# A change to a kernel

A Trainium2 kernel in Tile. Each change is traced through the code before it is run; then its result is given, and at the end why.

## The inputs

From the reference program:

~~~python
kernel_name = 'mk_adj_preln_d2_adj_512_87f22c'
def setup_inputs(seed: int = 0):
    np.random.seed(seed)
    _w = jnp.asarray
    def _rec_inputs():
        import jax
        import jax.numpy as jnp
        _gk = jax.random.key(seed)
        x = -0.0002928 + 1 * jax.random.normal(jax.random.fold_in(_gk, 1), (64, 256, 512), jnp.float32)
        _w = (1.0 + jnp.arange(256, dtype=jnp.float32)) ** -0.5
        _w = _w / _w.mean()
        _pij = jnp.clip(0.015625 * _w[:, None] * _w[None, :], 0.0, 1.0)
        _a = jax.random.uniform(jax.random.fold_in(_gk, 2), (64, 256, 256)) < _pij
        adj = _a
        return x, adj
    x, adj = _rec_inputs()
    def _L0_gnn_setup():
        import jax, jax.numpy as jnp
        import numpy as np
        QUERY_DIM = 512
        HEADS = 4
        DIM_HEAD = 64
        INNER = HEADS * DIM_HEAD
        B, N = (4, 2048)
        key = jax.random.key(seed)
        ks = jax.random.split(key, 6)
        s = 1.0 / np.sqrt(QUERY_DIM)
        x = jax.random.normal(ks[0], (B, N, QUERY_DIM), dtype=jnp.float32)
        adjacency_mask = jax.random.randint(ks[1], (B, N, N), 0, 2) > 0
        Wq = jax.random.normal(ks[2], (QUERY_DIM, INNER), dtype=jnp.float32) * s
        Wk = jax.random.normal(ks[3], (QUERY_DIM, INNER), dtype=jnp.float32) * s
        Wv = jax.random.normal(ks[4], (QUERY_DIM, INNER), dtype=jnp.float32) * s
        Wo = jax.random.normal(ks[5], (INNER, QUERY_DIM), dtype=jnp.float32) * (1.0 / np.sqrt(INNER))
        bo = jnp.zeros((QUERY_DIM,), dtype=jnp.float32)
        return {'x': x, 'adjacency_mask': adjacency_mask, 'Wq': Wq, 'Wk': Wk, 'Wv': Wv, 'Wo': Wo, 'bo': bo}
    _L0_gnn_all = _L0_gnn_setup()
    _L0_gnn_in = {k: v for k, v in _L0_gnn_all.items() if k in ('Wq', 'Wk', 'Wv', 'Wo', 'bo', )}
    del _L0_gnn_all
    def _L1_gnn_setup():
        import jax, jax.numpy as jnp
        import numpy as np
        EMB = 512
        HEADS = 8
        HEAD_DIM = 64
        INNER = HEADS * HEAD_DIM
        B, S = (2, 2048)
        SCALE = HEAD_DIM ** (-0.5)
        MIN_SCORE = -1000000000.0
        LN_EPS = 1e-05
        key = jax.random.key(seed)
        ks = jax.random.split(key, 6)
        x = jax.random.normal(ks[0], (B, S, EMB), dtype=jnp.float32)
        graph_mask = jax.random.uniform(ks[1], (B, S, S)) < 0.05
        gamma = jnp.ones((EMB,), jnp.float32)
        beta = jnp.zeros((EMB,), jnp.float32)
        w_qkv = jax.random.normal(ks[2], (3 * INNER, EMB), jnp.float32) * EMB ** (-0.5)
        w_out = jax.random.normal(ks[3], (EMB, INNER), jnp.float32) * INNER ** (-0.5)
        b_out = jnp.zeros((EMB,), jnp.float32)
        return {'x': x, 'graph_mask': graph_mask, 'gamma': gamma, 'beta': beta, 'w_qkv': w_qkv, 'w_out': w_out, 'b_out': b_out}
    _L1_gnn_all = _L1_gnn_setup()
    _L1_gnn_in = {k: v for k, v in _L1_gnn_all.items() if k in ('gamma', 'beta', 'w_qkv', 'w_out', 'b_out', )}
    del _L1_gnn_all
    return {
        "x": x,
        "adj": adj,
        "L0_gnn_Wq": _L0_gnn_in["Wq"],
        "L0_gnn_Wk": _L0_gnn_in["Wk"],
        "L0_gnn_Wv": _L0_gnn_in["Wv"],
        "L0_gnn_Wo": _L0_gnn_in["Wo"],
        "L0_gnn_bo": _L0_gnn_in["bo"],
        "L1_gnn_gamma": _L1_gnn_in["gamma"],
        "L1_gnn_beta": _L1_gnn_in["beta"],
        "L1_gnn_w_qkv": _L1_gnn_in["w_qkv"],
        "L1_gnn_w_out": _L1_gnn_in["w_out"],
        "L1_gnn_b_out": _L1_gnn_in["b_out"],
    }
~~~

## The kernel

This version passes the check below. Parts that the changes do not touch are left out, as marked.

~~~python
from contextlib import ExitStack
import concourse.bass as bass
import concourse.tile as tile
from concourse import mybir
from concourse.masks import make_identity
from concourse._compat import with_exitstack
FP = mybir.dt.float32
BF = mybir.dt.bfloat16
U8 = mybir.dt.uint8
I32 = mybir.dt.int32
AF = mybir.ActivationFunctionType
ALU = mybir.AluOpType
EPS = 1e-5
BIG = 1e30
SMAX = 3e38
LIMIT = 1e20
@with_exitstack
def general_path(
    ctx: ExitStack,
    tc: tile.TileContext,
    x: bass.AP,
    adj: bass.AP,
# ... lines 23 to 33 left out
):
    nc = tc.nc
    P = 128
    B, N, D = x.shape
    DH = 64
    G = 2
    NIC = N // P
    NT = G * NIC
    T = G * N
    NC = D // P
    I0 = wq.shape[1]
    I1 = w_out.shape[1]
    PR0, PR1 = I0 // P, I1 // P
    SCALE = DH ** -0.5
    const = ctx.enter_context(tc.tile_pool(name="gconst", bufs=1))
    io = ctx.enter_context(tc.tile_pool(name="gio", bufs=1))
    act = ctx.enter_context(tc.tile_pool(name="gact", bufs=1))
    sm = ctx.enter_context(tc.tile_pool(name="gsm", bufs=2))
    stat = ctx.enter_context(tc.tile_pool(name="gstat", bufs=2))
    ps_sc = ctx.enter_context(tc.tile_pool(name="gps_sc", bufs=3, space=bass.MemoryType.PSUM))
    ps_pt = ctx.enter_context(tc.tile_pool(name="gps_pt", bufs=2, space=bass.MemoryType.PSUM))
    ps_mm = ctx.enter_context(tc.tile_pool(name="gps_mm", bufs=3, space=bass.MemoryType.PSUM))
    ident = const.tile([P, P], FP, name="ident")
    make_identity(nc, ident)
    offdiag = const.tile([P, NIC, N], FP, name="offdiag")
# ... lines 59 to 63 left out
    mhalf = const.tile([P, NT], FP, name="mhalf")
    nc.gpsimd.memset(mhalf, -0.5)
    wqkv0 = const.tile([P, NC, 3, I0], FP, name="wqkv0")
    for k, w in enumerate((wq, wk, wv)):
        nc.scalar.dma_start(wqkv0[:, :, k, :], w.rearrange("(c p) o -> p c o", p=P))
    wo0 = const.tile([P, PR0, D], FP, name="wo0")
    nc.scalar.dma_start(wo0, wo.rearrange("(c p) o -> p c o", p=P))
    def row(v, name):
        t = const.tile([P, D], FP, name=name)
        nc.scalar.dma_start(t, bass.AP(tensor=v.tensor, offset=v.offset, ap=[[0, P], [1, D]]))
        return t
    bo_b = row(bo, "bo_b")
    bout_b = row(b_out, "bout_b")
    gb = const.tile([P, 2, NC], FP, name="gb")
    wqkv1 = const.tile([P, NC, 3 * I1], FP, name="wqkv1")
    wo1 = const.tile([P, PR1, D], FP, name="wo1")
    def late_weights():
        gbr = const.tile([2 * NC, P], FP, name="gbr")
        nc.scalar.dma_start(gbr[:NC], gamma.rearrange("(c p) -> c p", p=P))
        nc.scalar.dma_start(gbr[NC:], beta.rearrange("(c p) -> c p", p=P))
        pg = ps_mm.tile([P, 2, NC], FP, name="mm")
        nc.tensor.transpose(pg.rearrange("p a c -> p (a c)"), gbr, ident[:2 * NC, :2 * NC])
        nc.vector.tensor_copy(gb, pg)
        for src, dst in ((w_qkv, wqkv1), (w_out, wo1)):
            rows, nin = src.shape[0] // P, src.shape[1] // P
            for r0 in range(0, rows, 4):
                wr = act.tile([P, 4, src.shape[1]], FP, name="wr", tag=("h1", "oT1")[r0 // 4 % 2])
                nc.scalar.dma_start(wr, src[r0 * P:(r0 + 4) * P].rearrange("(r p) i -> p r i", p=P))
                for c in range(nin):
                    pw = ps_mm.tile([P, 4 * P], FP, name="mm")
# ... lines 94 to 98 left out
    def moments(src, name):
        mv = stat.tile([P, NT, 2], FP, name=name)
        for t in range(NT):
            bs = stat.tile([P, 6], FP, name="bs")
            nc.vector.bn_stats(bs, src[:, t, :])
            nc.vector.bn_aggr(mv[:, t, :], bs)
        return mv
    def rsqrt(var, name):
        r = stat.tile([P, NT], FP, name=name)
        nc.gpsimd.tensor_tensor(r, var, mhalf, ALU.pow)
        return r
    def center_scale(dst, src, mv, r):
        for t in range(NT):
            nc.vector.tensor_scalar(
                dst[:, t, :], src[:, t, :], mv[:, t, 0:1], r[:, t:t + 1],
                op0=ALU.subtract, op1=ALU.mult,
            )
    def transposed(h, name, evacuate):
        hT = act.tile([P, NC, T], FP, name=name)
        for c in range(NC):
            ph = ps_mm.tile([P, T], FP, name="mm")
            for t in range(NT):
                nc.tensor.transpose(ph[:, t * P:(t + 1) * P], h[:, t, c * P:(c + 1) * P], ident)
            evacuate(hT[:, c, :], ph, c)
        return hT
    def project(hT, w, inner, lyr):
        pairs = inner // P
        qT = act.tile([P, pairs, T], FP, name=f"qT{lyr}")
        kT = act.tile([P, pairs, T], FP, name=f"kT{lyr}")
        v = act.tile([P, NT, inner], FP, name=f"v{lyr}")
        for pr in range(pairs):
            for k, dst in ((0, qT), (1, kT)):
                pp = ps_mm.tile([P, T], FP, name="mm")
# ... lines 132 to 137 left out
        for t in range(NT):
            pv = ps_mm.tile([P, T], FP, name="mm")
# ... lines 140 to 146 left out
    def probs(qT, kT, neg, g, pr):
        sc = [ps_sc.tile([P, NIC, N], FP, name="sc") for _ in range(2)]
# ... lines 149 to 156 left out
        pm = sm.tile([P, 2, NIC, N], FP, name="pm")
        st = stat.tile([P, 3, 2, NIC], FP, name="st")
# ... lines 159 to 176 left out
    def weigh(pm, v, oT, g, pr):
        pT = sm.tile([P, 2, NIC, N], FP, name="pT")
        for e in range(2):
            pp = ps_pt.tile([P, NIC, N], FP, name="pt")
# ... lines 181 to 186 left out
        po = ps_mm.tile([P, T], FP, name="mm")
# ... lines 188 to 195 left out
    def attend(qkv, neg, pairs, lyr):
        qT, kT, v = qkv
        oT = act.tile([P, pairs, T], FP, name=f"oT{lyr}")
# ... lines 199 to 208 left out
    def combine(oT, w, pairs, res):
        for t in range(NT):
            po = ps_mm.tile([P, T], FP, name="mm")
            for pr in range(pairs):
                nc.tensor.matmul(
                    po[:, :D], oT[:, pr, t * P:(t + 1) * P], w[:, pr, :],
                    start=(pr == 0), stop=(pr == pairs - 1),
                )
            nc.vector.tensor_tensor(res[:, t, :], po[:, :D], res[:, t, :], ALU.add)
    def prepare(xt, ad):
        n0 = io.tile([P, NT, N], FP, name="n0")
        nc.gpsimd.tensor_scalar(n0, ad, -1.0, BIG, op0=ALU.add, op1=ALU.mult)
        n1 = io.tile([P, NT, N], FP, name="n1")
# ... lines 222 to 226 left out
        ve = stat.tile([P, NT], FP, name="ve0")
        nc.vector.tensor_scalar(ve, mv[:, :, 1], EPS, None, op0=ALU.add)
        h = act.tile([P, NT, D], FP, name="h0")
# ... lines 230 to 232 left out
        hT = transposed(
            h, "hT0", lambda d, p, c: nc.scalar.activation(d, p, AF.Relu)
        )
        qkv = project(hT, lambda c, k: wqkv0[:, c, k, :], I0, 0)
        return n0, n1, qkv
    def layer1_front(x1):
        mv = moments(x1, "mv1")
        ge = act.tile([P, NT, D], FP, name="h1")
# ... lines 241 to 245 left out
        ve = stat.tile([P, NT], FP, name="ve1")
# ... lines 247 to 252 left out
    def layer1_project(ge):
        hT = transposed(
            ge, "hT1",
            lambda d, p, c: nc.vector.tensor_scalar(
                d, p, gb[:, 0, c:c + 1], gb[:, 1, c:c + 1], op0=ALU.mult, op1=ALU.add
            ),
        )
        return project(hT, lambda c, k: wqkv1[:, c, k * I1:(k + 1) * I1], I1, 1)
    late_weights()
    with tc.For_i(0, B, G) as first:
        graphs = bass.ds(first, G)
        xt = io.tile([P, NT, D], FP, name="xt")
        nc.sync.dma_start(xt, x[graphs].rearrange("g (t p) d -> p (g t) d", p=P))
        ad = io.tile([P, NT, N], U8, name="ad")
        nc.sync.dma_start(ad, adj[graphs].rearrange("g (t p) j -> p (g t) j", p=P))
        n0, n1, qkv0 = prepare(xt, ad)
        oT0 = attend(qkv0, n0, PR0, 0)
        combine(oT0, wo0, PR0, xt)
        qkv1 = layer1_project(layer1_front(xt))
        oT1 = attend(qkv1, n1, PR1, 1)
# ... lines 273 to 293 left out
):
    nc = tc.nc
    P = 128
    B, N, D = x.shape
    DH = 64
    G = 2
    NSTEP = B // G
    NIC = N // P
    NT = G * NIC
    T = G * N
    NC = D // P
    I0 = wq.shape[1]
    I1 = w_out.shape[1]
    PR0, PR1 = I0 // P, I1 // P
    SCALE = DH ** -0.5
    const = ctx.enter_context(tc.tile_pool(name="const", bufs=1))
    io = ctx.enter_context(tc.tile_pool(name="io", bufs=2))
    act = ctx.enter_context(tc.tile_pool(name="act", bufs=1))
    sm = ctx.enter_context(tc.tile_pool(name="sm", bufs=2))
    stat = ctx.enter_context(tc.tile_pool(name="stat", bufs=4))
    dram = ctx.enter_context(tc.tile_pool(name="dram", bufs=2, space=bass.MemoryType.DRAM))
    ps_sc = ctx.enter_context(tc.tile_pool(name="ps_sc", bufs=4, space=bass.MemoryType.PSUM))
    ps_mm = ctx.enter_context(tc.tile_pool(name="ps_mm", bufs=1, space=bass.MemoryType.PSUM))
    ctx.enter_context(tc.manual_schedule(engines={mybir.EngineType.PE, mybir.EngineType.DVE, mybir.EngineType.Activation, mybir.EngineType.Pool}))
    banks, held = ["m0", "m1", "m2", "m3"], set()
    def mm_tile(shape, dt=FP, hold=False):
        tag = next(b for b in banks if b not in held)
        banks.remove(tag)
        banks.append(tag)
        if hold:
            held.add(tag)
        return ps_mm.tile(shape, dt, name="mm", tag=tag)
    identb = const.tile([P, P], BF, name="identb")
    nc.vector.tensor_copy(identb, ident)
    offdiag = const.tile([P, G, P], BF, name="offdiag")
    for g in range(G):
        nc.vector.tensor_scalar(offdiag[:, g, :], ident, -1.0, 1.0, op0=ALU.mult, op1=ALU.add)
    ones = const.tile([P, 32], FP, name="ones")
    nc.vector.memset(ones, 1.0)
    mhalf = const.tile([P, NT], FP, name="mhalf")
    nc.gpsimd.memset(mhalf, -0.5)
    NB = 7
    A_OF = {(0, 0): 0, (0, 1): 1, (1, 0): 2, (1, 1): 3}
    B_OF = ((0, 8, 7), (1, 3, 1))
    PRODUCT = {1: (0, 0), 2: (1, 1), 3: (6, 2), 4: (3, 6), 5: (2, 3), 6: (4, 4), 7: (5, 5)}
    def weight_sum(eng, w, i):
        n, a, b, op = (
            (5, 0, 2, ALU.subtract), (2, 2, 3, ALU.add), (4, 2, 0, ALU.subtract), (6, 1, 4, ALU.subtract),
        )[i]
        eng.tensor_tensor(w[:, n], w[:, a], w[:, b], op)
    def act_sums0(b, eng=nc.gpsimd):
        eng.tensor_tensor(b[:, 3], b[:, 7], b[:, 0], ALU.subtract)
    def act_sums1(b, eng=nc.gpsimd):
        eng.tensor_tensor(b[:, 4], b[:, 2], b[:, 3], ALU.subtract)
        eng.tensor_tensor(b[:, 5], b[:, 2], b[:, 7], ALU.subtract)
        eng.tensor_tensor(b[:, 6], b[:, 1], b[:, 4], ALU.subtract)
    H0, H1, HD = I0 // 2, I1 // 2, D // 2
    HC, HP1 = NC // 2, PR1 // 2
    wqk0 = const.tile([P, NB, HC, 2, H0], FP, name="wqk0")
    wv0 = const.tile([P, NC, I0], FP, name="wv0")
    wo0 = const.tile([P, PR0, D], FP, name="wo0")
    wqkv1 = const.tile([P, NB, HC, 3, H1], FP, name="wqkv1")
    wo1 = const.tile([P, NB, HP1, HD], FP, name="wo1")
    bo_b = const.tile([P, D], FP, name="bo_b")
    bout_b = const.tile([P, D], FP, name="bout_b")
    gb = const.tile([P, 2, NC], FP, name="gb")
    def first_weights():
        for i in range(2):
            for k, w in enumerate((wq, wk)):
                nc.sync.dma_start(
                    wqk0[:, 2 * i:2 * i + 2, :, k, :].rearrange("p j c o -> p (j c) o"),
                    w[:, i * H0:(i + 1) * H0].rearrange("(c p) o -> p c o", p=P),
                )
        nc.scalar.dma_start(wv0, wv.rearrange("(c p) o -> p c o", p=P))
        nc.scalar.dma_start(wo0, wo.rearrange("(c p) o -> p c o", p=P))
        for v, t in ((bo, bo_b), (b_out, bout_b)):
            nc.scalar.dma_start(t, bass.AP(tensor=v.tensor, offset=v.offset, ap=[[0, P], [1, D]]))
        gbr = sm.tile([2 * NC, P], FP, name="gbr", tag="inv", bufs=1)
        nc.scalar.dma_start(gbr[:NC], gamma.rearrange("(c p) -> c p", p=P))
        nc.scalar.dma_start(gbr[NC:], beta.rearrange("(c p) -> c p", p=P))
        return gbr
    def gamma_beta(gbr):
        pg = mm_tile([P, 2, NC])
        nc.tensor.transpose(pg.rearrange("p a c -> p (a c)"), gbr, ident[:2 * NC, :2 * NC])
        nc.vector.tensor_copy(gb, pg)
    def weight_loads():
        pair = act.tile([P, 2, 4, D], FP, name="wr", tag="oT1")
        blocks = [
            pair[:, 0], pair[:, 1],
            act.tile([P, 4, D], FP, name="wr", tag="v1"), io.tile([P, 4, D], FP, name="wr", tag="xt"),
        ]
        for n, wr in enumerate(blocks):
            src, r0 = (w_qkv, 4 * n) if n < 3 else (w_out, 0)
            nc.scalar.dma_start(wr, src[r0 * P:(r0 + 4) * P].rearrange("(r p) i -> p r i", p=P))
        return blocks
    def weight_block(wr, n, c):
        pw = mm_tile([P, 4 * P])
        for r in range(4):
            nc.tensor.transpose(pw[:, r * P:(r + 1) * P], wr[:, r, c * P:(c + 1) * P], ident)
        for i in range(2):
            blk = A_OF[i, c // HC]
            dst = wqkv1[:, blk, c % HC, n, :] if n < 3 else wo1[:, blk, c % HC, :]
            copy = nc.vector.tensor_copy if i == 0 and c % 2 == 0 else nc.scalar.copy
            copy(dst, pw[:, i * H1:(i + 1) * H1])
    S = [dict() for _ in range(NSTEP)]
    def load_h(s):
        h = act.tile([P, NT, D], FP, name="h")
        src = x[s * G:(s + 1) * G].rearrange("g (t p) d -> p (g t) d", p=P)
        if s == 0:
            for t in range(NT):
                nc.sync.dma_start(h[:, t, :], src[:, t, :])
        else:
            nc.sync.dma_start(h, src)
        ad = io.tile([P, NT, N], U8, name="ad", bufs=1)
        nc.sync.dma_start(ad, adj[s * G:(s + 1) * G].rearrange("g (t p) j -> p (g t) j", p=P))
        S[s].update(h=h, ad=ad)
    def load_x(s):
        xt = io.tile([P, NT, D], FP, name="xt")
        nc.sync.dma_start(xt, x[s * G:(s + 1) * G].rearrange("g (t p) d -> p (g t) d", p=P))
        S[s]["xt"] = xt
    def first_bias(s):
        xt = S[s]["xt"]
        for t in range(NT):
            nc.gpsimd.tensor_tensor(xt[:, t, :], xt[:, t, :], bo_b, ALU.add)
    def adjacency_cast(s):
        S[s]["adb"] = act.tile([P, NT, N], BF, name="adb", tag="ab")
        nc.gpsimd.tensor_copy(S[s]["adb"], S[s]["ad"])
    def neighbours(s, g):
        st = S[s]
        if g == 0:
            st["any"] = stat.tile([P, NT], FP, name="any_of", bufs=2)
        rows = slice(g * NIC, (g + 1) * NIC)
        nc.vector.tensor_reduce(
            st["any"][:, rows], st["ad"][:, rows], axis=mybir.AxisListType.X, op=ALU.max
        )
    def spread_neighbours(s):
        row = dram.tile([NT, P], FP, name="row")
        nc.sync.dma_start(row.rearrange("t p -> p t"), S[s]["any"])
        ne = S[s]["ne"] = act.tile([P, T], FP, name="ne")
        nc.sync.dma_start(ne, bass.AP(tensor=row.tensor, offset=row.offset, ap=[[0, P], [1, T]]))
    def adjacency_turn(s):
        adb = S[s]["adb"]
        pa = mm_tile([P, NIC, G, N], BF)
        for g in range(G):
            for kc in range(NIC):
                for ic in range(NIC):
                    nc.tensor.transpose(
                        pa[:, kc, g, ic * P:(ic + 1) * P],
                        adb[:, g * NIC + ic, kc * P:(kc + 1) * P], identb,
                    )
        S[s]["adT"] = act.tile([P, NIC, G, N], BF, name="adT", tag="ab")
        nc.scalar.copy(S[s]["adT"], pa)
    def masks(s):
        st = S[s]
        adT = st["adT"]
        n1 = st["n1"] = act.tile([P, NIC, G, N], BF, name="n1", bufs=3)
        n0 = st["n0"] = act.tile([P, NIC, G, N], BF, name="n0")
        nc.gpsimd.tensor_scalar(n1, adT, -1.0, BIG, op0=ALU.add, op1=ALU.mult)
        for kc in range(NIC):
            nc.gpsimd.tensor_tensor(
                n0[:, kc].rearrange("p g n -> p (g n)"),
                n1[:, kc].rearrange("p g n -> p (g n)"), st["ne"], ALU.mult,
            )
        for kc in range(NIC):
            v = n1[:, kc, :, kc * P:(kc + 1) * P]
            nc.gpsimd.tensor_tensor(v, v, offdiag, ALU.mult)
    def moments(mv, src, t):
        bs = stat.tile([P, 6], FP, name="bs")
        nc.vector.bn_stats(bs, src[:, t, :])
        nc.vector.bn_aggr(mv[:, t, 0:2], bs)
    def row_scales(s, var):
        st = S[s]
        st["r"] = stat.tile([P, NT], FP, name="r", bufs=3)
        st["mr"] = stat.tile([P, NT], FP, name="mr", bufs=3)
        nc.gpsimd.tensor_tensor(st["r"], var, mhalf, ALU.pow)
        nc.gpsimd.tensor_scalar(
            st["mr"], st["mean"][:, :, 0], -1.0, 0.0, op0=ALU.mult, op1=ALU.add
        )
        nc.gpsimd.tensor_tensor(st["mr"], st["mr"], st["r"], ALU.mult)
    def scale_row(s, t):
        h, r, mr = S[s]["h"], S[s]["r"][:, t:t + 1], S[s]["mr"][:, t:t + 1]
        if s == 0 and t % 2:
            nc.vector.tensor_scalar(h[:, t, :], h[:, t, :], r, mr, op0=ALU.mult, op1=ALU.add)
        else:
            nc.scalar.activation(h[:, t, :], h[:, t, :], AF.Identity, bias=mr, scale=r)
    def norm0(s, t):
        st = S[s]
        if t == 0:
            st["mean"] = stat.tile([P, NT, 2], FP, name="mv0", bufs=2)
        moments(st["mean"], st["h"], t)
        if t == NT - 1:
            ve = stat.tile([P, NT], FP, name="ve0", bufs=2)
            nc.gpsimd.tensor_scalar(
                ve, st["mean"][:, :, 1], EPS, 1.0, op0=ALU.add, op1=ALU.mult
            )
            row_scales(s, ve)
    def norm1(s, t):
        st, x1 = S[s], S[s]["xt"]
        if t == 0:
            st["mv"] = stat.tile([P, NT, 3], FP, name="mv1", bufs=2)
            st["mean"] = stat.tile([P, NT, 2], FP, name="mg", bufs=2)
            st["h"] = act.tile([P, NT, D], FP, name="h")
        mv, h = st["mv"], st["h"]
        moments(mv, x1, t)
        nc.scalar.mul(mv[:, t, 2:3], mv[:, t, 0:1], -1.0)
        nc.scalar.activation(h[:, t, :], x1[:, t, :], AF.Relu, bias=mv[:, t, 2:3])
    def second_bias(s, t):
        x1 = S[s]["xt"]
        nc.gpsimd.tensor_tensor(x1[:, t, :], x1[:, t, :], bout_b, ALU.add)
    def norm1_rest(s, t):
        st = S[s]
        mv, mg, h = st["mv"], st["mean"], st["h"]
        moments(mg, h, t)
        if t == NT - 1:
            ve = stat.tile([P, NT], FP, name="ve1", bufs=2)
            nc.gpsimd.tensor_scalar(ve, mv[:, :, 1], EPS, EPS, op0=ALU.add, op1=ALU.mult)
            nc.gpsimd.tensor_tensor(ve, ve, mg[:, :, 1], ALU.add)
            row_scales(s, ve)
    def transpose_h(s, lyr, c):
        st = S[s]
        if c == 0:
            st["hT"] = act.tile([P, NB + 1, HC, N], FP, name="hT")
        ph = mm_tile([P, G, N])
        pv = ph.rearrange("p g n -> p (g n)")
        for t in range(NT):
            nc.tensor.transpose(pv[:, t * P:(t + 1) * P], st["h"][:, t, c * P:(c + 1) * P], ident)
        b0, b1, step = B_OF[c // HC]
        dst = st["hT"][:, b0:b1:step, c % HC, :]
        if lyr == 0:
            nc.scalar.activation(dst, ph, AF.Relu)
        else:
            nc.scalar.activation(
                dst, ph, AF.Identity, bias=gb[:, 1, c:c + 1], scale=gb[:, 0, c:c + 1]
            )
    def evacuate(n, bank, region):
        r11, r12, r21, r22 = region
        add = nc.vector.tensor_tensor
        if n == 1:
            nc.scalar.copy(r21, bank)
        elif n == 6:
            add(r21, bank, r21, ALU.add)
        elif n == 5:
            add(r22, bank, r21, ALU.add)
        elif n == 7:
            add(r22, bank, r22, ALU.add)
        elif n == 2:
            nc.scalar.copy(r11, bank)
        elif n == 3:
            add(r12, bank, r21, ALU.add)
        else:
            add(r21, bank, r21, ALU.add)
    def accumulate(n, bank, region, u, last):
        r11, r12, r21, r22 = region
        add = nc.vector.tensor_tensor
        if n == 1:
            nc.scalar.copy(u, bank)
        elif n == 6:
            add(u, bank, u, ALU.add)
        elif n in (5, 7):
            add(r22, bank, r22, ALU.add)
        elif n == 2:
            add(r11, bank, r11, ALU.add)
        elif n == 4:
            add(r21, bank, r21, ALU.add)
        else:
            add(r12, bank, r12, ALU.add)
        sums = SUM_U_LAST if last else SUM_U
        if n in sums:
            r = region[sums[n]]
            (nc.vector if last else nc.gpsimd).tensor_tensor(r, r, u, ALU.add)
    SUM_U = {7: 3, 3: 1, 4: 2}
    SUM_U_LAST = {6: 1, 7: 3, 4: 2}
    SHARED = {2: 1, 4: 7, 3: 5}
    def bank_of(st, key, n, width):
        if n not in SHARED:
            hold = n in SHARED.values()
            bank = mm_tile([P, 2, width], hold=hold)
            if hold:
                st[key, n] = bank, banks[-1]
            return bank, True
        bank, tag = st.pop((key, SHARED[n]))
        held.remove(tag)
        banks.remove(tag)
        banks.append(tag)
        return bank, False
    def project_qk(s, lyr, a, n):
        st = S[s]
        half, w = (PR0, PR1)[lyr] // 2, (wqk0, wqkv1)[lyr]
        if n == 1:
            for pr in (a, a + half):
                st["qk", lyr, pr] = sm.tile([P, 2, T], FP, name="qk", bufs=3)
        t0, t1 = st["qk", lyr, a], st["qk", lyr, a + half]
        bank, first = bank_of(st, ("qk", a), n, N)
        wa, ba = PRODUCT[n]
        for k in range(2):
            for c in range(HC):
                nc.tensor.matmul(
                    bank[:, k, :], w[:, wa, c, k, a * P:(a + 1) * P], st["hT"][:, ba, c, :],
                    start=first and (k, c) == (0, 0), stop=(k, c) == (1, HC - 1),
                    skip_group_check=True,
                )
        def rest():
            evacuate(n, bank, (t0[:, :, :N], t0[:, :, N:], t1[:, :, :N], t1[:, :, N:]))
            if lyr == 0 and n in (3, 4):
                t = t0 if n == 3 else t1
                nc.gpsimd.tensor_tensor(t[:, 0, :], t[:, 0, :], st["ne"], ALU.mult)
        return rest
    def token_rows(out_tile, width):
        return [
            out_tile[:, j * NIC:(j + 1) * NIC, i * width:(i + 1) * width]
            for i in range(2) for j in range(2)
        ]
    def project_v0(s, t):
        st = S[s]
        if t == 0:
            st["v0"] = act.tile([P, NT, I0], FP, name="v0")
        bank = mm_tile([P, I0])
        for c in range(NC):
# ... lines 612 to 616 left out
            )
        return lambda: nc.scalar.copy(st["v0"][:, t, :], bank)
    def project_v1(s, n):
        st = S[s]
        if n == 1:
            st["v1"] = act.tile([P, NT, I1], FP, name="v1")
        bank, first = bank_of(st, "v", n, H1)
        wa, ba = PRODUCT[n]
        for t in range(NIC):
            for c in range(HC):
                nc.tensor.matmul(
                    bank[:, t, :], st["hT"][:, ba, c, t * P:(t + 1) * P], wqkv1[:, wa, c, 2, :],
                    start=first and (t, c) == (0, 0), stop=(t, c) == (NIC - 1, HC - 1),
                    skip_group_check=True,
                )
        return lambda: evacuate(n, bank, token_rows(st["v1"], H1))
    def combine0(s, t):
        st = S[s]
        bank = mm_tile([P, D])
        for pr in range(PR0):
            nc.tensor.matmul(
                bank, st["oT0"][:, pr, t // NIC, t % NIC * P:(t % NIC + 1) * P], wo0[:, pr, :],
                start=(pr == 0), stop=(pr == PR0 - 1),
            )
        return lambda: nc.vector.tensor_tensor(st["xt"][:, t, :], bank, st["xt"][:, t, :], ALU.add)
    def combine1(s, n):
        st = S[s]
        if n == 1:
            st["u"] = sm.tile([P, NIC, HD], FP, name="u", bufs=1)
        bank, first = bank_of(st, "c", n, HD)
        wa, ba = PRODUCT[n]
        for t in range(NIC):
            for c in range(HP1):
                nc.tensor.matmul(
                    bank[:, t, :], st["oT1"][:, ba, c, t * P:(t + 1) * P], wo1[:, wa, c, :],
                    start=first and (t, c) == (0, 0), stop=(t, c) == (NIC - 1, HP1 - 1),
                    skip_group_check=True,
                )
        return lambda: accumulate(n, bank, token_rows(st["xt"], HD), st["u"], s == NSTEP - 1)
    def store_block(s, i, j):
        rows, cols = slice(j * NIC, (j + 1) * NIC), slice(i * HD, (i + 1) * HD)
        nc.sync.dma_start(
            out[s * G + j, :, cols].rearrange("(t p) d -> p t d", p=P), S[s]["xt"][:, rows, cols]
        )
    def store(s):
        nc.sync.dma_start(
            out[s * G:(s + 1) * G].rearrange("g (t p) d -> p (g t) d", p=P), S[s]["xt"]
        )
    units = [0]
    def scores(s, lyr, pr):
        st = S[s]
        qk = st.pop(("qk", lyr, pr))
        sc = [[ps_sc.tile([P, NIC, N], FP, name="sc") for e in range(2)] for g in range(G)]
        for g in range(G):
# ... lines 671 to 678 left out
        p = [sm.tile([P, G, NIC, N], FP, name="p", bufs=4) for _ in range(2)]
        pd = sm.tile([P, 2, G, N], FP, name="pd", bufs=1)
        st["sc", lyr, pr], st["p", lyr, pr] = sc, (p, pd)
    def mask_scores(s, lyr, pr, g):
        st = S[s]
        sc, (p, pd), neg = st["sc", lyr, pr][g], st["p", lyr, pr], st[f"n{lyr}"]
        for e in range(2):
            nc.vector.tensor_tensor(p[e][:, g], sc[e], neg[:, :, g, :], ALU.add)
    def exponentials(s, lyr, pr, g):
        p, pd = S[s]["p", lyr, pr]
        for e in range(2):
            nc.scalar.activation(p[e][:, g], p[e][:, g], AF.Exp, scale=SCALE)
    def engine_of(s, lyr, pr):
        return nc.vector if (s, lyr) == (NSTEP - 1, 1) and pr in (1, 3) else nc.gpsimd
    def key_halves(s, lyr, pr, e):
        p, pd = S[s]["p", lyr, pr]
        engine_of(s, lyr, pr).tensor_tensor(pd[:, e], p[e][:, :, 0, :], p[e][:, :, 1, :], ALU.add)
    def weigh(s, lyr, pr, first):
        st = S[s]
        p, pd = st.pop(("p", lyr, pr))
        po = ps_sc.tile([P, G, N], FP, name="sc")
        for g in range(G):
            for kc in range(NIC):
                for r0 in range(0, P, 32):
                    nc.tensor.matmul(
                        po[r0:r0 + 32, g, :],
                        st[f"v{lyr}"][:, g * NIC + kc, pr * P + r0:pr * P + r0 + 32],
                        p[r0 // DH][:, g, kc, :], start=(kc == 0), stop=(kc == NIC - 1),
                    )
        if lyr == 0:
            if first:
                st["oT0"] = act.tile([P, PR0, G, N], FP, name="oT0")
            dst = st["oT0"][:, pr]
        else:
            if first:
                st["oT1"] = act.tile([P, NB + 1, HP1, N], FP, name="oT1")
            b0, b1, step = B_OF[pr // HP1]
            dst = st["oT1"][:, b0:b1:step, pr % HP1, :]
        nc.scalar.copy(dst, po)
        sums = mm_tile([P, N])
        for g in range(G):
            for e in range(2):
                r0 = 32 * (2 * g + e)
                nc.tensor.matmul(
                    sums[r0:r0 + 32, :], ones, pd[:, e, g, :], start=True, stop=True
                )
        st["dst", lyr, pr] = dst, sums
    def invert(s, lyr, pr):
        st = S[s]
        dst, sums = st["dst", lyr, pr]
        inv = sm.tile([P, N], FP, name="inv", bufs=1)
        for i in range(2):
# ... lines 731 to 736 left out
        invb = sm.tile([P, G, N], FP, name="invb", bufs=1)
        for g in range(G):
            for e in range(2):
                r0 = 32 * (2 * g + e)
                for d0 in range(e * DH, (e + 1) * DH, 32):
                    queue = nc.scalar if d0 % DH and (s, lyr, pr) == (NSTEP - 1, 1, 3) else nc.sync
                    queue.dma_start(invb[d0:d0 + 32, g, :], inv[r0:r0 + 32, :])
        st["dst", lyr, pr] = dst, invb
    def normalise(s, lyr, pr):
        dst, invb = S[s].pop(("dst", lyr, pr))
        engine_of(s, lyr, pr).tensor_tensor(dst, dst, invb, ALU.mult)
    PERIOD = 6.13
    LAST = 0.001
    events = []
    def at(period, place, fn, *args):
        events.append((period * PERIOD + place, len(events), fn, args))
    def at_dense(period, place, length, fn, *args):
        rest = []
        at(period, place, lambda: rest.append(fn(*args)))
        at(period, place + length - LAST, lambda: rest[0]())
    def at_set(period, place, order, fn, *args):
        for i, n in enumerate(order):
            at_dense(period, place + i / 7, 1 / 7, fn, *args, n)
    SET = (1, 6, 5, 2, 7, 3, 4)
    SETC = (1, 5, 2, 6, 7, 3, 4)
    def visit(period, w, prev, cur):
        w -= 0.0003
        if 0 <= prev[0] < NSTEP:
            at(period, w, weigh, *prev)
            last = prev[:2] == (NSTEP - 1, 1)
            at(period, w + (0.05 if last and prev[2] in (1, 3) else 0), invert, *prev[:3])
            at(period, w + (0.63 if prev[1:3] == (1, 1) else 0.55), normalise, *prev[:3])
        if 0 <= cur[0] < NSTEP:
            at(period, w, scores, *cur)
            at(period, w, mask_scores, *cur, 0)
            at(period, w + 0.05, exponentials, *cur, 0)
            at(period, w + 1 / 7, mask_scores, *cur, 1)
            at(period, w + 0.18, exponentials, *cur, 1)
            at(period, w + 0.2, key_halves, *cur, 0)
            at(period, w + 0.3, key_halves, *cur, 1)
    AT_C0, AT_Q0, AT_V0, AT_H1, AT_C1 = 3.0, 3.57, 4.57, 5.13, 5.131
    for s in range(-1, NSTEP):
        p = s
        if s >= 0:
            visit(p, 0.0, (s + 1, 0, 0, True), (s + 1, 0, 1))
            visit(p, 1.0, (s + 1, 0, 1, False), (s, 1, 0))
        visit(p, 2.0, (s, 1, 0, True), (s, 1, 2))
        visit(p, 3.0, (s, 1, 2, False), (s, 1, 1))
        visit(p, AT_Q0 + 2 / 7, (s, 1, 1, False), (s, 1, 3))
        if s >= 0:
            visit(p, AT_V0, (s, 1, 3, False), (s + 2, 0, 0))
    visit(-2, AT_V0, (-1, 0, 0, True), (0, 0, 0))
    visit(-2, AT_H1, (0, 0, 0, True), (0, 0, 1))
    visit(-2, AT_H1 + 0.67, (0, 0, 1, False), (-1, 0, 0))
    visit(-1, 2.3, (-1, 0, 0, False), (1, 0, 0))
    for s in range(NSTEP):
        p = s - 2
        if s == 1:
            p -= 3.93 / PERIOD
        at(p - 1 if s != 1 else -2, 5.7 if s != 1 else 3.2, load_h, s)
        at(p, (2.9, 2.4)[s] if s < 2 else 0.2, adjacency_cast, s)
        for t in range(NT):
            at(p, 0.5 + 0.4 * t if s != 1 else 1.8 + 0.2 * t, norm0, s, t)
            at(p, 2.3 + 0.1 * t if s != 1 else 2.6 + 0.1 * t, scale_row, s, t)
        for g in range(G):
            at(p, (1.8, 2.7)[s] if s < 2 else 0.58 + 0.14 * g, neighbours, s, g)
        at(p, (1.81, 2.71)[s] if s < 2 else 0.75, spread_neighbours, s)
        at(p, (3.146, 3.584)[s] if s < 2 else 2.2, adjacency_turn, s)
        at(p, (3.3, 3.727)[s] if s < 2 else 2.75, masks, s)
        for c in range(NC):
            at(p, AT_C0 + 0.14 * (c // 2) + 0.001 * c, transpose_h, s, 0, c)
        at(p, AT_C0 + 0.1, lambda s=s: act_sums0(S[s]["hT"]))
        at(p, AT_C0 + 0.2, lambda s=s: act_sums1(S[s]["hT"]))
        at_set(p, AT_Q0 if s != 1 else 3.3, SET, project_qk, s, 0, 0)
        for t in range(NT):
            at_dense(p, AT_V0 + 0.14 * t, 0.14, project_v0, s, t)
        p = s - 1
        if s == 0:
            p -= 2.23 / PERIOD
        at(p, 1.0 if s else 0.0, load_x, s)
        at(p, 1.8 if s else 0.8, first_bias, s)
        for t in range(NT):
            at_dense(p, AT_C0 + 0.01 + 0.14 * t, 0.14, combine0, s, t)
            at(p, AT_C0 + 0.3 + 0.14 * t, norm1, s, t)
            at(p, (3.55, 3.7, 4.05, 4.2)[t], norm1_rest, s, t)
            at(p, 3.62 + 0.08 * t, second_bias, s, t)
            at(p, 4.5 + 0.1 * t, scale_row, s, t)
        for c in range(NC):
            at(p, AT_H1 + 0.0001 * c, transpose_h, s, 1, c)
        at(p, AT_C1 + 0.15, lambda s=s: act_sums0(S[s]["hT"]))
        at(p, AT_C1 + 0.5, lambda s=s: act_sums1(S[s]["hT"]))
        p = s
        at_set(p, 0.0, SET, project_qk, s, 1, 0)
        at_set(p, 1.0, SET, project_v1, s)
        at_set(p, 2.0, SET, project_qk, s, 1, 1)
        at(p, 4.55, lambda s=s: act_sums0(S[s]["oT1"], engine_of(s, 1, 1)))
        if s < NSTEP - 1:
            at(p, AT_C1 + 0.1, lambda s=s: act_sums1(S[s]["oT1"]))
            at_set(p, AT_C1, SETC, combine1, s)
            at(p, 6.3, store, s)
        else:
            at(p, AT_C1 + 0.4, lambda s=s: act_sums1(S[s]["oT1"], nc.vector))
            at_set(p, AT_C1, (1, 5, 2, 3, 6, 7, 4), combine1, s)
            for n, (i, j) in enumerate(((0, 0), (0, 1), (1, 1), (1, 0))):
                at(p, AT_C1 + (3, 6, 6, 7)[n] / 7, store_block, s, i, j)
    gbr, blocks = [], []
    at(-3, 5.71, lambda: gbr.append(first_weights()))
    for i in range(4):
        at(-2, 2.75, weight_sum, nc.vector, wqk0, i)
    at(-2, 3.5, lambda: blocks.extend(weight_loads()))
    at(-2, AT_V0 + 0.2, lambda: gamma_beta(gbr[0]))
    for i in range(16):
        place = 3.3 - 3.93 + 1 / 7 - 0.0005 if i < 4 else 0.2 + 0.07 * i if i < 8 else 1.34 + 0.1 * (i - 8)
        at(-1, place, lambda i=i: weight_block(blocks[i // 4], i // 4, i % 4))
    for i in range(4):
        at(-1, 0.1 + 0.01 * i, weight_sum, nc.vector, wqkv1[:, :, :, 0, :], i)
        at(-1, 1.0 + 0.01 * i, weight_sum, nc.vector, wqkv1[:, :, :, 1, :], i)
        at(0, 0.2 + i / 7, weight_sum, nc.vector, wqkv1[:, :, :, 2, :], i)
        at(0, 1.3 + 0.5 * i, weight_sum, nc.gpsimd, wo1, i)
    for _, _, fn, args in sorted(events, key=lambda e: e[:2]):
        fn(*args)
def kernel_body(tc, *args):
    nc = tc.nc
    B, N, _ = args[0].shape
    P = 128
    with tc.tile_pool(name="guard", bufs=1) as guard:
        extremes = guard.tile([P, B // 2 * 6], FP, name="extremes")
        ident = guard.tile([P, P], FP, name="ident")
        make_identity(nc, ident)
        fast_path(tc, *args, ident, extremes)
        safe = guard.tile([1, 1], I32, name="safe")
        with tc.tile_pool(name="gps", bufs=1, space=bass.MemoryType.PSUM) as ps:
            top = guard.tile([P, 1], FP, name="top")
            nc.vector.tensor_reduce(top, extremes, axis=mybir.AxisListType.X, op=ALU.max)
            row = ps.tile([1, P], FP, name="row")
            nc.tensor.transpose(row, top, ident)
            all_top = guard.tile([1, 1], FP, name="all_top")
            nc.vector.tensor_reduce(all_top, row, axis=mybir.AxisListType.X, op=ALU.max)
            nc.vector.tensor_scalar(safe, all_top, LIMIT, None, op0=ALU.is_le)
        flag = nc.values_load(safe[0:1, 0:1], min_val=0, max_val=1, skip_runtime_bounds_check_because="a comparison gives 0 or 1")
        with tc.If(flag < 1):
            general_path(tc, *args)
_INS = ['x', 'adj', 'L0_gnn_Wq', 'L0_gnn_Wk', 'L0_gnn_Wv', 'L0_gnn_Wo', 'L0_gnn_bo',
        'L1_gnn_gamma', 'L1_gnn_beta', 'L1_gnn_w_qkv', 'L1_gnn_w_out', 'L1_gnn_b_out']
_OUTS = [((64, 256, 512), 'float32')]
def kernel(**inputs):
# ... lines 883 to 889 left out
    for name in _INS:
        a = _np.ascontiguousarray(inputs[name])
        arrays[f"in_{name}_dram"] = a
        args.append(nc.dram_tensor(f"in_{name}_dram", a.shape, _mybir.dt.from_np(a.dtype), kind="ExternalInput").ap())
    for i, (shape, dtype) in enumerate(_OUTS):
        dt = _mybir.dt.from_np(_np.dtype(dtype))
        args.append(nc.dram_tensor(f"out_{i}_dram", shape, dt, kind="ExternalOutput").ap())
# ... lines 897 to 902 left out
~~~

## The check

Each version is built for the chip and then run in the instruction-level simulator with its race detector on. The run must end, and the outputs must be finite and agree with the reference within bounds. A version can fail by a data race, a semaphore race, a deadlock, NaN or inf, wrong values, a read of memory that it has not written, or a refusal by the build. The simulator fills memory that was never written with NaN and refuses most reads of bytes that still belong to an earlier tile. Tile gives a tile its slot at its first write; tiles of one tag take their slots in the order in which the code first writes them, while other ready work may be reordered; a deadlock over slots is found when the kernel is built.

## Change 1, to the kernel above

~~~diff
--- before.py
+++ after.py
@@ -335,6 +335,7 @@
     NB = 7
     A_OF = {(0, 0): 0, (0, 1): 1, (1, 0): 2, (1, 1): 3}
     B_OF = ((0, 8, 7), (1, 3, 1))
+    O_OF = ((0, 6, 5), (1, 3, 1))
     PRODUCT = {1: (0, 0), 2: (1, 1), 3: (6, 2), 4: (3, 6), 5: (2, 3), 6: (4, 4), 7: (5, 5)}
     def weight_sum(eng, w, i):
         n, a, b, op = (
@@ -342,16 +343,16 @@
         )[i]
         eng.tensor_tensor(w[:, n], w[:, a], w[:, b], op)
     def act_sums0(b, eng=nc.gpsimd):
-        eng.tensor_tensor(b[:, 3], b[:, 7], b[:, 0], ALU.subtract)
+        eng.tensor_tensor(b[:, 3], b[:, 7 if b.shape[1] > NB else 5], b[:, 0], ALU.subtract)
     def act_sums1(b, eng=nc.gpsimd):
         eng.tensor_tensor(b[:, 4], b[:, 2], b[:, 3], ALU.subtract)
-        eng.tensor_tensor(b[:, 5], b[:, 2], b[:, 7], ALU.subtract)
+        eng.tensor_tensor(b[:, 5], b[:, 2], b[:, 7 if b.shape[1] > NB else 5], ALU.subtract)
         eng.tensor_tensor(b[:, 6], b[:, 1], b[:, 4], ALU.subtract)
     H0, H1, HD = I0 // 2, I1 // 2, D // 2
-    HC, HP1 = NC // 2, PR1 // 2
+    HC, HP0, HP1 = NC // 2, PR0 // 2, PR1 // 2
     wqk0 = const.tile([P, NB, HC, 2, H0], FP, name="wqk0")
     wv0 = const.tile([P, NC, I0], FP, name="wv0")
-    wo0 = const.tile([P, PR0, D], FP, name="wo0")
+    wo0 = const.tile([P, NB, HP0, HD], FP, name="wo0")
     wqkv1 = const.tile([P, NB, HC, 3, H1], FP, name="wqkv1")
     wo1 = const.tile([P, NB, HP1, HD], FP, name="wo1")
     bo_b = const.tile([P, D], FP, name="bo_b")
@@ -365,7 +366,11 @@
                     w[:, i * H0:(i + 1) * H0].rearrange("(c p) o -> p c o", p=P),
                 )
         nc.scalar.dma_start(wv0, wv.rearrange("(c p) o -> p c o", p=P))
-        nc.scalar.dma_start(wo0, wo.rearrange("(c p) o -> p c o", p=P))
+        for i in range(2):
+            nc.scalar.dma_start(
+                wo0[:, 2 * i:2 * i + 2].rearrange("p j c o -> p (j c) o"),
+                wo[:, i * HD:(i + 1) * HD].rearrange("(c p) o -> p c o", p=P),
+            )
         for v, t in ((bo, bo_b), (b_out, bout_b)):
             nc.scalar.dma_start(t, bass.AP(tensor=v.tensor, offset=v.offset, ap=[[0, P], [1, D]]))
         gbr = sm.tile([2 * NC, P], FP, name="gbr", tag="inv", bufs=1)
@@ -421,15 +426,15 @@
     def neighbours(s, g):
         st = S[s]
         if g == 0:
-            st["any"] = stat.tile([P, NT], FP, name="any_of", bufs=2)
+            st["any"] = stat.tile([P, NT], BF, name="any_of", bufs=2)
         rows = slice(g * NIC, (g + 1) * NIC)
         nc.vector.tensor_reduce(
             st["any"][:, rows], st["ad"][:, rows], axis=mybir.AxisListType.X, op=ALU.max
         )
     def spread_neighbours(s):
-        row = dram.tile([NT, P], FP, name="row")
+        row = dram.tile([NT, P], BF, name="row")
         nc.sync.dma_start(row.rearrange("t p -> p t"), S[s]["any"])
-        ne = S[s]["ne"] = act.tile([P, T], FP, name="ne")
+        ne = S[s]["ne"] = act.tile([P, T], BF, name="ne")
         nc.sync.dma_start(ne, bass.AP(tensor=row.tensor, offset=row.offset, ap=[[0, P], [1, T]]))
     def adjacency_turn(s):
         adb = S[s]["adb"]
@@ -487,9 +492,10 @@
                 ve, st["mean"][:, :, 1], EPS, 1.0, op0=ALU.add, op1=ALU.mult
             )
             row_scales(s, ve)
-    def norm1(s, t):
-        st, x1 = S[s], S[s]["xt"]
-        if t == 0:
+    NORM1 = (2, 3, 0, 1)
+    def norm1(s, k):
+        st, x1, t = S[s], S[s]["xt"], NORM1[k]
+        if k == 0:
             st["mv"] = stat.tile([P, NT, 3], FP, name="mv1", bufs=2)
             st["mean"] = stat.tile([P, NT, 2], FP, name="mg", bufs=2)
             st["h"] = act.tile([P, NT, D], FP, name="h")
@@ -500,11 +506,11 @@
     def second_bias(s, t):
         x1 = S[s]["xt"]
         nc.gpsimd.tensor_tensor(x1[:, t, :], x1[:, t, :], bout_b, ALU.add)
-    def norm1_rest(s, t):
-        st = S[s]
+    def norm1_rest(s, k):
+        st, t = S[s], NORM1[k]
         mv, mg, h = st["mv"], st["mean"], st["h"]
         moments(mg, h, t)
-        if t == NT - 1:
+        if k == NT - 1:
             ve = stat.tile([P, NT], FP, name="ve1", bufs=2)
             nc.gpsimd.tensor_scalar(ve, mv[:, :, 1], EPS, EPS, op0=ALU.add, op1=ALU.mult)
             nc.gpsimd.tensor_tensor(ve, ve, mg[:, :, 1], ALU.add)
@@ -581,7 +587,7 @@
         half, w = (PR0, PR1)[lyr] // 2, (wqk0, wqkv1)[lyr]
         if n == 1:
             for pr in (a, a + half):
-                st["qk", lyr, pr] = sm.tile([P, 2, T], FP, name="qk", bufs=3)
+                st["qk", lyr, pr] = sm.tile([P, 2, T], FP, name="qk", bufs=2)
         t0, t1 = st["qk", lyr, a], st["qk", lyr, a + half]
         bank, first = bank_of(st, ("qk", a), n, N)
         wa, ba = PRODUCT[n]
@@ -630,29 +636,22 @@
                     skip_group_check=True,
                 )
         return lambda: evacuate(n, bank, token_rows(st["v1"], H1))
-    def combine0(s, t):
-        st = S[s]
-        bank = mm_tile([P, D])
-        for pr in range(PR0):
-            nc.tensor.matmul(
-                bank, st["oT0"][:, pr, t // NIC, t % NIC * P:(t % NIC + 1) * P], wo0[:, pr, :],
-                start=(pr == 0), stop=(pr == PR0 - 1),
-            )
-        return lambda: nc.vector.tensor_tensor(st["xt"][:, t, :], bank, st["xt"][:, t, :], ALU.add)
-    def combine1(s, n):
+    def combine(s, lyr, n):
         st = S[s]
         if n == 1:
             st["u"] = sm.tile([P, NIC, HD], FP, name="u", bufs=1)
+        oT, w, half = st[f"oT{lyr}"], (wo0, wo1)[lyr], (HP0, HP1)[lyr]
         bank, first = bank_of(st, "c", n, HD)
         wa, ba = PRODUCT[n]
         for t in range(NIC):
-            for c in range(HP1):
+            for c in range(half):
                 nc.tensor.matmul(
-                    bank[:, t, :], st["oT1"][:, ba, c, t * P:(t + 1) * P], wo1[:, wa, c, :],
-                    start=first and (t, c) == (0, 0), stop=(t, c) == (NIC - 1, HP1 - 1),
+                    bank[:, t, :], oT[:, ba, c, t * P:(t + 1) * P], w[:, wa, c, :],
+                    start=first and (t, c) == (0, 0), stop=(t, c) == (NIC - 1, half - 1),
                     skip_group_check=True,
                 )
-        return lambda: accumulate(n, bank, token_rows(st["xt"], HD), st["u"], s == NSTEP - 1)
+        last = (s, lyr) == (NSTEP - 1, 1)
+        return lambda: accumulate(n, bank, token_rows(st["xt"], HD), st["u"], last)
     def store_block(s, i, j):
         rows, cols = slice(j * NIC, (j + 1) * NIC), slice(i * HD, (i + 1) * HD)
         nc.sync.dma_start(
@@ -707,13 +706,12 @@
                     )
         if lyr == 0:
             if first:
-                st["oT0"] = act.tile([P, PR0, G, N], FP, name="oT0")
-            dst = st["oT0"][:, pr]
-        else:
-            if first:
-                st["oT1"] = act.tile([P, NB + 1, HP1, N], FP, name="oT1")
-            b0, b1, step = B_OF[pr // HP1]
-            dst = st["oT1"][:, b0:b1:step, pr % HP1, :]
+                st["oT0"] = act.tile([P, NB, HP0, N], FP, name="oT0")
+        elif first:
+            st["oT1"] = act.tile([P, NB, HP1, N], FP, name="oT1")
+        half = (HP0, HP1)[lyr]
+        b0, b1, step = O_OF[pr // half]
+        dst = st[f"oT{lyr}"][:, b0:b1:step, pr % half, :]
         nc.scalar.copy(dst, po)
         sums = mm_tile([P, N])
         for g in range(G):
@@ -745,7 +743,7 @@
     def normalise(s, lyr, pr):
         dst, invb = S[s].pop(("dst", lyr, pr))
         engine_of(s, lyr, pr).tensor_tensor(dst, dst, invb, ALU.mult)
-    PERIOD = 6.13
+    PERIOD = 6.2
     LAST = 0.001
     events = []
     def at(period, place, fn, *args):
@@ -759,6 +757,7 @@
             at_dense(period, place + i / 7, 1 / 7, fn, *args, n)
     SET = (1, 6, 5, 2, 7, 3, 4)
     SETC = (1, 5, 2, 6, 7, 3, 4)
+    SETC0 = (1, 6, 5, 2, 7, 3, 4)
     def visit(period, w, prev, cur):
         w -= 0.0003
         if 0 <= prev[0] < NSTEP:
@@ -774,7 +773,10 @@
             at(period, w + 0.18, exponentials, *cur, 1)
             at(period, w + 0.2, key_halves, *cur, 0)
             at(period, w + 0.3, key_halves, *cur, 1)
-    AT_C0, AT_Q0, AT_V0, AT_H1, AT_C1 = 3.0, 3.57, 4.57, 5.13, 5.131
+            if cur[1:] == (0, 1):
+                at(period + 1, 1.75, lambda: act_sums0(S[cur[0]]["oT0"]))
+                at(period + 1, 1.76, lambda: act_sums1(S[cur[0]]["oT0"]))
+    AT_C0, AT_Q0, AT_V0, AT_H1, AT_C1 = 3.0, 3.64, 4.64, 5.2, 5.201
     for s in range(-1, NSTEP):
         p = s
         if s >= 0:
@@ -782,7 +784,7 @@
             visit(p, 1.0, (s + 1, 0, 1, False), (s, 1, 0))
         visit(p, 2.0, (s, 1, 0, True), (s, 1, 2))
         visit(p, 3.0, (s, 1, 2, False), (s, 1, 1))
-        visit(p, AT_Q0 + 2 / 7, (s, 1, 1, False), (s, 1, 3))
+        visit(p, AT_Q0, (s, 1, 1, False), (s, 1, 3))
         if s >= 0:
             visit(p, AT_V0, (s, 1, 3, False), (s + 2, 0, 0))
     visit(-2, AT_V0, (-1, 0, 0, True), (0, 0, 0))
@@ -804,9 +806,9 @@
         at(p, (3.146, 3.584)[s] if s < 2 else 2.2, adjacency_turn, s)
         at(p, (3.3, 3.727)[s] if s < 2 else 2.75, masks, s)
         for c in range(NC):
-            at(p, AT_C0 + 0.14 * (c // 2) + 0.001 * c, transpose_h, s, 0, c)
+            at(p, AT_C0 + 0.001 * c, transpose_h, s, 0, c)
         at(p, AT_C0 + 0.1, lambda s=s: act_sums0(S[s]["hT"]))
-        at(p, AT_C0 + 0.2, lambda s=s: act_sums1(S[s]["hT"]))
+        at(p, AT_C0 + (0.2 if s < 2 else 0.35), lambda s=s: act_sums1(S[s]["hT"]))
         at_set(p, AT_Q0 if s != 1 else 3.3, SET, project_qk, s, 0, 0)
         for t in range(NT):
             at_dense(p, AT_V0 + 0.14 * t, 0.14, project_v0, s, t)
@@ -815,12 +817,13 @@
             p -= 2.23 / PERIOD
         at(p, 1.0 if s else 0.0, load_x, s)
         at(p, 1.8 if s else 0.8, first_bias, s)
-        for t in range(NT):
-            at_dense(p, AT_C0 + 0.01 + 0.14 * t, 0.14, combine0, s, t)
-            at(p, AT_C0 + 0.3 + 0.14 * t, norm1, s, t)
-            at(p, (3.55, 3.7, 4.05, 4.2)[t], norm1_rest, s, t)
-            at(p, 3.62 + 0.08 * t, second_bias, s, t)
-            at(p, 4.5 + 0.1 * t, scale_row, s, t)
+        for i, n in enumerate(SETC0):
+            at_dense(p, AT_C0 + 0.14 + i / 14, 1 / 14, combine, s, 0, n)
+        for t in range(NT):
+            at(p, (3.8, 3.82, 3.94, 3.96)[t], norm1, s, t)
+            at(p, (4.08, 4.1, 4.22, 4.24)[t], norm1_rest, s, t)
+            at(p, 4.0 + 0.08 * t, second_bias, s, t)
+            at(p, 4.6 + 0.1 * t, scale_row, s, t)
         for c in range(NC):
             at(p, AT_H1 + 0.0001 * c, transpose_h, s, 1, c)
         at(p, AT_C1 + 0.15, lambda s=s: act_sums0(S[s]["hT"]))
@@ -832,17 +835,18 @@
         at(p, 4.55, lambda s=s: act_sums0(S[s]["oT1"], engine_of(s, 1, 1)))
         if s < NSTEP - 1:
             at(p, AT_C1 + 0.1, lambda s=s: act_sums1(S[s]["oT1"]))
-            at_set(p, AT_C1, SETC, combine1, s)
+            at_set(p, AT_C1, SETC, combine, s, 1)
             at(p, 6.3, store, s)
         else:
             at(p, AT_C1 + 0.4, lambda s=s: act_sums1(S[s]["oT1"], nc.vector))
-            at_set(p, AT_C1, (1, 5, 2, 3, 6, 7, 4), combine1, s)
+            at_set(p, AT_C1, (1, 5, 2, 3, 6, 7, 4), combine, s, 1)
             for n, (i, j) in enumerate(((0, 0), (0, 1), (1, 1), (1, 0))):
                 at(p, AT_C1 + (3, 6, 6, 7)[n] / 7, store_block, s, i, j)
     gbr, blocks = [], []
     at(-3, 5.71, lambda: gbr.append(first_weights()))
     for i in range(4):
         at(-2, 2.75, weight_sum, nc.vector, wqk0, i)
+        at(-2, AT_V0, weight_sum, nc.vector, wo0, i)
     at(-2, 3.5, lambda: blocks.extend(weight_loads()))
     at(-2, AT_V0 + 0.2, lambda: gamma_beta(gbr[0]))
     for i in range(16):
~~~

### Trace

1. The diff in order.
 - `O_OF` maps the second token half of column block 0 to block 5 instead of 7. `act_sums0/1` pick block 7 or 5 by `b.shape[1] > NB`.
 - `wo0` becomes [P,7,HP0,HD], loaded by two DMAs.
 - `any_of`, `row` and `ne` become BF16.
 - `norm1`/`norm1_rest` visit t in order 2,3,0,1.
 - `qk` goes from 3 slots to 2.
 - `combine0`/`combine1` merge into a seven-product `combine` that uses `u`.
 - `oT0` is [P,7,HP0,N], `oT1` [P,7,HP1,N].
 - PERIOD is 6.2 and the places move. `visit` adds `act_sums0/1` on `oT0`. `weight_sum` on `wo0` is added at (-2, AT_V0).

2. Block map. PR0 = 256/128 = 2, so HP0 = 1; PR1 = 4, HP1 = 2. `b0:b1:step` gives 0,5 for `pr // half == 0` and 1,2 for 1. The sums are b3 = b5-b0, b4 = b2-b3, b5 = b2-b5 (in place, same access pattern) and b6 = b1-b4. PRODUCT reads blocks 0..6 only, so raw block 5 is needed only until the second line of `act_sums1`. For hT, shape[1] = 8 > 7 still selects block 7. The map is sound provided the sums run after both normalises and before the products.

3. `wo0`. `wo0[:, 2*i:2*i+2]` is [P,2,1,256], flattened to [P,2,256], against wo[:, half] as [P,2,256]. Block 2i+j is column half i, row block j, which agrees with `A_OF`. `weight_sum` writes 5, 2, 4, 6 in the same order as for the other weights, traced at -12.4+4.64 = -7.76. `first_weights` is traced at -18.6+5.71 = -12.89. Written before read.

4. BF16 `ne`: values 0 and 1 are exact. The reduction is a max, not a sum. The DRAM row and the broadcast both have the same 2-byte dtype, so no cast is done by the DMA on nc.sync. Whether the builder's low-precision check covers a max is not printed; a small residual doubt.

5. `qk` with two slots. Layer-1 pair (1,3) is made at s,2.0; its readers are `scores` at 3.0-0.0003 and, after the move, at 3.64-0.0003. The next layer-0 pair has its first evacuation just before 3.64+1/7. Its readers are at 4.64-0.0003 and at the next period's 0-0.0003, ahead of the pair made at 0.0. That pair's readers are at 1.0 and 2.0-0.0003, ahead of 2.0. At the start, step 1's set begins at -6.2-3.93+3.3 = -6.83, after the (0,0,1) scores at about -7.2. Two slots are enough.

6. `oT1` order at s: `normalise` for pr 1 at 3.64+0.63 = 4.27, `act_sums0` at 4.55, `normalise` for pr 3 at 4.64+0.55 = 5.19, `combine` from 5.201, `act_sums1` at 5.301. Product 5 needs block 3, which is there. Product 6, at 5.201+3/7 = 5.63, needs block 4, which is there. For the last step the sums at 5.601 precede product 6 at 5.77. This closes.

7. Is `oT0` summed before its combine? The added line is `at(period + 1, 1.75, lambda: act_sums0(S[cur[0]]["oT0"]))`, reached when `cur[1:] == (0, 1)`. In steady state the call is `visit(p, 0.0, (s + 1, 0, 0, True), (s + 1, 0, 1))` with p = s. Let k = s+1. The events for k are:
 - `weigh(k,0,0)`, which makes oT0, at 6.2(k-1);
 - `weigh(k,0,1)` at 6.2(k-1)+1.0, with its `normalise` at +1.55;
 - `combine(k, 0, n)`, with `p = s - 1` for its own s = k, from 6.2(k-1)+3.14;
 - the sums, at 6.2k+1.75 = 6.2(k-1)+7.95.
 So the sums are traced 4.81 units after the combine starts. `at` adds `period * PERIOD + place` with no wrap and the list is sorted by it, so nothing brings the sums forward.

8. First trip, k = 0: `visit(-2, AT_H1, ...)` puts the sums at -6.2+1.75 = -4.45. The combine has p = -1-2.23/6.2, so it starts at -6.2-2.23+3.14 = -5.29, and its seven products end near -4.79. All are before -4.45. Product 6, second in SETC0, reads `oT[:, 4]`, written by nobody yet: `weigh` has written only 0, 5, 1 and 2. In simulation this would be a read of unwritten memory.

9. Does the build get that far? `oT0` is in `act`, bufs=1. Take k = 1: its sums are at 6.2+1.75 = 7.95. Step 2's `oT0` is made by `weigh(2,0,0)` at 6.2-0.0003, and its first write is `nc.scalar.copy(dst, po)`. That write needs step 1's tile released, and a release depends on all accessors, the sums at 7.95 among them. The sums default to `eng=nc.gpsimd`.

10. Is there a way round on GpSimd? `manual_schedule` lists PE, DVE, Activation and Pool, so these engines keep the written order. Pool's `normalise(2,0,0)` is at 6.2+0.55 = 6.75, before 7.95; `engine_of` returns nc.gpsimd there. It multiplies `dst` in step 2's `oT0`, so it waits for the Scalar copy. The cycle: Scalar copy → release of step 1's `oT0` → Pool sums at 7.95 → Pool `normalise(2,0,0)` at 6.75 → Scalar copy. It closes with no data-dependent part. For k = 0 there is no such cycle, because step 1's tile starts at about 0, after -4.45. From k = 1 on it is certain.

11. Remaining places. `u` has one slot: layer 0 of s+1 uses it over s,3.14..3.64 and layer 1 of s over 5.2..6.2, in turn. `norm1` with k maps each t once, and the k == 0 and k == 3 guards allocate and finish correctly. `accumulate` for SETC0: u is made by 1, completed by 6; r22 takes 5, 7 and then u at 7; r12 takes 3 then u; r21 takes 4 then u. Each region gets its full terms.

12. Weighing. Two faults come from the same line: unwritten blocks 3, 4 and 6 (and a raw 5) read by the layer-0 combine, and a slot cycle on `oT0` from step 1 to step 2. The cycle is met while the kernel is built, before any simulated read, so it comes first. The forecast is a deadlock over the `oT0` slot; should the build somehow order it, the unwritten read follows.

Verdict before the run: it deadlocks (chance of passing: 3 in 100).

### Result

The version was refused by the build.

~~~text
ValueError: Not enough space for pool "stat" with 0.75 kb per partition, max_allocated=0 in MemoryType.SB. There was 0.5625 kb per partition left
  Pool allocated at kernel.py:313
  line 902, in kernel: kernel_body(tc, *args)
  line 866, in kernel_body: with tc.tile_pool(name="guard", bufs=1) as guard:
~~~

## Trying a fix

The build finds 0.5625 kb per partition where "stat" needs 0.75, so 192 bytes are missing. The change adds 3072 bytes each to `wo0` and `oT0`, and frees 4096 in `qk` and 1024 in `ne`: net 1024. Its 2048 on `oT1` is not freed, because the `wr` pair of tag "oT1" still takes 2*4*512*4 = 16384 bytes. A repair must free 192 bytes. `offdiag` holds two equal [P, P] copies; one frees 256. Shrinking the shared slot would instead need a new home for a `wr` block. Behind this lie the late sums of steps 7 to 10: `period + 1, 1.75` must be `period, w + 1.75`, between second normalise and combine.

~~~diff
--- before.py
+++ after.py
@@ -326,7 +326,6 @@
     identb = const.tile([P, P], BF, name="identb")
     nc.vector.tensor_copy(identb, ident)
-    offdiag = const.tile([P, G, P], BF, name="offdiag")
-    for g in range(G):
-        nc.vector.tensor_scalar(offdiag[:, g, :], ident, -1.0, 1.0, op0=ALU.mult, op1=ALU.add)
+    offdiag = const.tile([P, P], BF, name="offdiag")
+    nc.vector.tensor_scalar(offdiag, ident, -1.0, 1.0, op0=ALU.mult, op1=ALU.add)
     ones = const.tile([P, 32], FP, name="ones")
     nc.vector.memset(ones, 1.0)
@@ -461,6 +460,7 @@
             )
         for kc in range(NIC):
-            v = n1[:, kc, :, kc * P:(kc + 1) * P]
-            nc.gpsimd.tensor_tensor(v, v, offdiag, ALU.mult)
+            for g in range(G):
+                v = n1[:, kc, g, kc * P:(kc + 1) * P]
+                nc.gpsimd.tensor_tensor(v, v, offdiag, ALU.mult)
     def moments(mv, src, t):
         bs = stat.tile([P, 6], FP, name="bs")
@@ -775,6 +775,6 @@
             at(period, w + 0.3, key_halves, *cur, 1)
             if cur[1:] == (0, 1):
-                at(period + 1, 1.75, lambda: act_sums0(S[cur[0]]["oT0"]))
-                at(period + 1, 1.76, lambda: act_sums1(S[cur[0]]["oT0"]))
+                at(period, w + 1.75, lambda: act_sums0(S[cur[0]]["oT0"]))
+                at(period, w + 1.76, lambda: act_sums1(S[cur[0]]["oT0"]))
     AT_C0, AT_Q0, AT_V0, AT_H1, AT_C1 = 3.0, 3.64, 4.64, 5.2, 5.201
     for s in range(-1, NSTEP):
~~~

With 256 bytes back, 0.8125 kb faces 0.75, leaving 64 bytes. For step 0 the sums come at -5.45, after the normalise at -5.98 and before the combine at -5.29; later steps have 1.55, 1.75 and 3.14 within a period, which also opens the slot cycle. The split mask product covers the same elements. Remaining risks are the BF16 max reduction, the held PSUM banks at the start, and padding not seen in print; they look small. Chance of passing: 84 in 100.

The patched version passed the check.

The run confirms that the pools now fit and that the whole kernel agrees with the reference. It does not prove the moved sums alone. The patch cures the space fault and keeps every part of the change except the late sums. It gives up one diagonal product over both graphs per `kc` for two on Pool. The patched version was not run on a chip.

## Why change 1 failed

The deciding rule is Tile's: tiles of one tag share slots of the size of the largest, and every pool open at once must fit in a partition together. By the message and the net growth of 1024, the kernel before the change had 832 bytes left after `stat`. The growth exceeds that reserve by the 192 bytes that are missing. The refused pool had not itself grown.

On a chip. The build refuses this version, so no program exists and nothing reaches a chip.

The trace in hindsight. No step added up space. Step 1 listed the new shapes of `wo0`, `oT0` and `oT1` and the lost `qk` slot, and step 5 tested those slots for order only; that the whole still fits was assumed.

The printed fast-path tiles, with `guard`, sum to 213024 bytes per partition after the change. That is 32 above the 212992 of the roughly 208 KiB that the Trainium skill calls usable, so the tally was due. It gives 736 bytes left before `stat` where the message gives 576; the other 160 are not identified, and the verdict is the same.

Step 12, "The cycle is met while the kernel is built, before any simulated read, so it comes first", overlooked another build refusal. The late `oT0` sums of steps 7 to 10 follow from `at(period + 1, 1.75, ...)`, but neither the deadlock nor the unwritten read was ever reached by a run. The patched version does not have that fault.

To carry over. When a change enlarges tiles in a nearly full SBUF, add up every pool in padded bytes per partition. Count a shrunken tile as a saving only after checking that no other tile with its tag keeps the slot at the old size.
